# A change to a kernel

A Trainium2 kernel in Tile for eight cores. Each change is traced through the code before it is run; then its result is given, and at the end why.

## The inputs

From the reference program:

~~~python
kernel_name = 'mk_conv_preact_d1_conv_nhwc256_868303'
_drawn_inputs = setup_float32
def setup_float32(seed: int = 0):
    np.random.seed(seed)
    _w = jnp.asarray
    def _rec_inputs():
        import jax
        import jax.numpy as jnp
        _gk = jax.random.key(0)
        x = 7.22e-05 + 1 * jax.random.normal(jax.random.fold_in(_gk, 1), (32, 32, 32, 256), jnp.float32)
        return x
    x = _rec_inputs()
    def _L0_conv_setup():
        import jax, jax.numpy as jnp
        import numpy as np
        C = 256
        key = jax.random.key(0)
        ks = jax.random.split(key, 9)
        B, H, W = (32, 32, 32)
        s = C ** (-0.5)
        inputs = jax.random.normal(ks[0], (B, H, W, C), jnp.float32)
        Wq = jax.random.normal(ks[1], (C, C), jnp.float32) * s
        Wk = jax.random.normal(ks[2], (C, C), jnp.float32) * s
        Wv = jax.random.normal(ks[3], (C, C), jnp.float32) * s
        Wo = jax.random.normal(ks[4], (C, C), jnp.float32) * s
        bq = jnp.zeros((C,), jnp.float32)
        bk = jnp.zeros((C,), jnp.float32)
        bv = jnp.zeros((C,), jnp.float32)
        bo = jnp.zeros((C,), jnp.float32)
        return {'inputs': inputs, 'Wq': Wq, 'bq': bq, 'Wk': Wk, 'bk': bk, 'Wv': Wv, 'bv': bv, 'Wo': Wo, 'bo': bo}
    _L0_conv_all = _L0_conv_setup()
    _L0_conv_in = {k: v for k, v in _L0_conv_all.items() if k in ('Wq', 'bq', 'Wk', 'bk', 'Wv', 'bv', 'Wo', 'bo', )}
    del _L0_conv_all
    return {
        "x": x,
        "L0_conv_Wq": _L0_conv_in["Wq"],
        "L0_conv_bq": _L0_conv_in["bq"],
        "L0_conv_Wk": _L0_conv_in["Wk"],
        "L0_conv_bk": _L0_conv_in["bk"],
        "L0_conv_Wv": _L0_conv_in["Wv"],
        "L0_conv_bv": _L0_conv_in["bv"],
        "L0_conv_Wo": _L0_conv_in["Wo"],
        "L0_conv_bo": _L0_conv_in["bo"],
    }
def setup_float32(seed=0):
    import zlib
    import numpy as np
    out = dict(_drawn_inputs(seed))
    spreads = {'L0_conv_bq': (0.0, 0.8),
     'L0_conv_bk': (0.0, 0.8),
     'L0_conv_bv': (0.0, 0.1),
     'L0_conv_bo': (0.0, 0.1)}
    factors = {}
    for name, (base, spread) in spreads.items():
        noise = np.random.default_rng([zlib.crc32(name.encode()), seed]).standard_normal(out[name].shape)
        drawn = base * np.exp(spread * noise) if base else spread * noise
        out[name] = jnp.asarray(drawn.astype(out[name].dtype))
    for name, factor in factors.items():
        out[name] = (out[name] * factor).astype(out[name].dtype)
    return out
def setup_inputs():
    return {k: jnp.asarray(v).astype(jnp.bfloat16) for k, v in setup_float32(0).items()}
~~~

## The kernel

This version passes the check below.

~~~python
from contextlib import ExitStack
import concourse.bass as bass
import concourse.tile as tile
from concourse import mybir
from concourse.kernels.custom_comms import collective
from concourse.libnrt import (
    PhysicalAddress,
    get_dma_mask_from_physical,
    logical_to_physical_core_id,
)
F32 = mybir.dt.float32
BF16 = mybir.dt.bfloat16
ALU = mybir.AluOpType
ACT = mybir.ActivationFunctionType
ET = mybir.EngineType
N_CORES = 8
B = 4
C = 256
T = 1024
VW = 264
QT = 256
NQ = B * T // 128
DEN_LO, DEN_HI = 1e-25, 1e25
PIECES = [(0, 0, 8), (1, 0, 4), (1, 4, 4), (2, 0, 4), (2, 4, 2), (2, 6, 1), (2, 7, 1)] + [
    (3, j, 1) for j in range(8)]
SOLO = len(PIECES) - 2
UNITS = [(b, q, QT) for b in range(B) for q in range(0, T, QT)][:-1] + [
    (B - 1, T - QT, QT // 2), (B - 1, T - QT // 2, QT // 2)]
def input_shard_spec():
    return {"x": (("core_a", "core_b", "hbm"), None, None, None)}
def _phys(arm, rank):
    base = arm.logical - arm.logical % 8
    return logical_to_physical_core_id(base + rank, arm.node_id_4 & 1, trn_type="TRN2")
def kernel(tc, ins, outs):
    nc = tc.nc
    x, out = ins["x"], outs[0]
    x_rows = x[:, :, :, :].rearrange("b h w c -> b (h w) c")
    x_d = x_rows.rearrange("b (j p) c -> b p j c", p=128)
    out_d = out[:, :, :, :].rearrange("b h w c -> b (h w) c").rearrange(
        "(r b) (j p) c -> b p r j c", b=B, p=128)
    with ExitStack() as es:
        const = es.enter_context(tc.sbuf_pool(name="const", bufs=1))
        big = es.enter_context(tc.sbuf_pool(name="big", bufs=1))
        work = es.enter_context(tc.sbuf_pool(name="work", bufs=2))
        ppool = es.enter_context(tc.sbuf_pool(name="ppool", bufs=3))
        small = es.enter_context(tc.sbuf_pool(name="small", bufs=4))
        ps_s = es.enter_context(tc.psum_pool(name="ps_s", bufs=4))
        ps_o = es.enter_context(tc.psum_pool(name="ps_o", bufs=2))
        ps_p = es.enter_context(tc.psum_pool(name="ps_p", bufs=2))
        xn_all = big.tile([128, B, 8, C], BF16, name="xn_all")
        xT_all = big.tile([128, B, 2, T], BF16, name="xT_all")
        xn = [xn_all[:, b, :, :] for b in range(B)]
        xT = [xT_all[:, b, :, :] for b in range(B)]
        wq = const.tile([128, 2, C], BF16, name="wq")
        wk = const.tile([128, 2, C], BF16, name="wk")
        wv = const.tile([128, 2, C], BF16, name="wv")
        wo = const.tile([128, 2, C], BF16, name="wo")
        bqc = const.tile([128, 2], BF16, name="bqc")
        bvc = const.tile([128, 2], BF16, name="bvc")
        bor = const.tile([1, C], BF16, name="bor")
        for i in range(4):
            nc.sync.dma_start(out=xn[0][:, 2 * i:2 * i + 2, :], in_=x_d[0][:, 2 * i:2 * i + 2, :])
        for t, nm in ((wq, "L0_conv_Wq"), (wk, "L0_conv_Wk"), (wv, "L0_conv_Wv"), (wo, "L0_conv_Wo")):
            nc.sync.dma_start(out=t[:], in_=ins[nm][:, :].rearrange("(k p) c -> p k c", p=128))
        with nc.allow_non_contiguous_dma(reason="256 bias values, one per partition"):
            nc.sync.dma_start(out=bqc[:], in_=ins["L0_conv_bq"][:].rearrange("(e p) -> p e", p=128))
            nc.sync.dma_start(out=bvc[:], in_=ins["L0_conv_bv"][:].rearrange("(e p) -> p e", p=128))
        nc.sync.dma_start(out=bor[:], in_=ins["L0_conv_bo"][None, :])
        for b in range(1, B):
            nc.sync.dma_start_transpose(out=xT[b], in_=x_rows[b])
        for b in range(1, B):
            nc.sync.dma_start(out=xn[b], in_=x_d[b])
        es.enter_context(tc.manual_schedule(engines={ET.PE, ET.DVE, ET.Activation, ET.Pool}))
        warm = const.tile([128, 128], BF16, name="warm")
        nc.vector.memset(warm[:], 0.0)
        ident = const.tile([128, 128], BF16, name="ident")
        nc.gpsimd.memset(ident[:], 1.0)
        nc.gpsimd.affine_select(out=ident[:], in_=ident[:], pattern=[[-1, 128]], base=0,
                                channel_multiplier=1, compare_op=ALU.is_equal, fill=0.0)
        gmat = const.tile([128, 16, 8], F32, name="gmat")
        nc.gpsimd.memset(gmat[:], 1.0 / 8.0)
        nc.gpsimd.affine_select(out=gmat[:], in_=gmat[:], pattern=[[-8, 16], [0, 8]], base=0,
                                channel_multiplier=1, compare_op=ALU.is_ge, fill=0.0)
        nc.gpsimd.affine_select(out=gmat[:], in_=gmat[:], pattern=[[8, 16], [0, 8]], base=7,
                                channel_multiplier=-1, compare_op=ALU.is_ge, fill=0.0)
        gmat0 = const.tile([128, 16, 8], F32, name="gmat0")
        nc.gpsimd.tensor_scalar(gmat0[:], gmat[:], 1.0 / T, None, ALU.mult)
        ones = const.tile([128, 128], BF16, name="ones")
        nc.vector.memset(ones[:], 1.0)
        mhalf = const.tile([128, 2], F32, name="mhalf")
        nc.vector.memset(mhalf[:], -0.5)
        vt = [big.tile([128, 8, VW], BF16, name=f"vt{i}") for i in range(2)]
        for v in vt:
            nc.vector.memset(v[:, :, C:C + 1], 1.0)
        mm = const.tile([128, 2, C], BF16, name="mm")
        wp = const.tile([128, 2, C], BF16, name="wp")
        mm0 = const.tile([128, 2, C], BF16, name="mm0")
        wp0 = const.tile([128, 2, C], BF16, name="wp0")
        rstd0 = const.tile([128, 2], F32, name="rstd0")
        ucol = const.tile([128, 2], F32, name="ucol")
        bb = const.tile([128, C], F32, name="bb")
        bvs = const.tile([128, 2, 128], BF16, name="bvs")
        wT = {}
        def evac(eng, out, in_):
            (nc.scalar.copy if eng is nc.scalar else eng.tensor_copy)(out=out, in_=in_)
        def w_transpose(nm, w, eng, pool=(ps_o, "o")):
            t = const.tile([128, 2, C], BF16, name=f"w{nm}T")
            pt = pool[0].tile([128, 2, C], BF16, name="pt", tag=pool[1])
            for e in range(2):
                for k in range(2):
                    nc.tensor.transpose(pt[:, e, k * 128:(k + 1) * 128],
                                        w[:, k, e * 128:(e + 1) * 128], ident[:])
            evac(eng, t[:], pt[:])
            wT[nm] = t
        def w_product(dst, lt, rt, engs, pool=(ps_o, "o")):
            for c in range(2):
                pm = pool[0].tile([128, C], F32, name="pm", tag=pool[1])
                for e in range(2):
                    nc.tensor.matmul(pm[:], lhsT=lt[:, e, c * 128:(c + 1) * 128],
                                     rhs=rt[:, e, :], start=(e == 0), stop=(e == 1))
                evac(engs[c], dst[:, c, :], pm[:])
        def u_col():
            pu = ps_p.tile([128, 2], F32, name="pu", tag="p")
            for c in range(2):
                for e in range(2):
                    nc.tensor.matmul(pu[:, c:c + 1], lhsT=wT["k"][:, e, c * 128:(c + 1) * 128],
                                     rhs=bqc[:, e:e + 1], start=(e == 0), stop=(e == 1))
            evac(nc.scalar, ucol[:], pu[:])
        def b_row():
            pbb = ps_o.tile([128, C], F32, name="pbb", tag="o")
            for e in range(2):
                nc.tensor.matmul(pbb[:], lhsT=bvs[:, e, :], rhs=wo[:, e, :], start=(e == 0), stop=False)
            nc.tensor.matmul(pbb[:], lhsT=ones[0:1, :], rhs=bor[:], start=False, stop=True)
            nc.vector.tensor_copy(out=bb[:], in_=pbb[:])
        def group(pg, mv, mat, rstd):
            nc.tensor.matmul(pg.rearrange("p a b -> p (a b)"), lhsT=mat[:].rearrange("p a b -> p (a b)"),
                             rhs=mv[:].rearrange("p a b -> p (a b)"), start=True, stop=True)
            g = small.tile([128, 2], F32, name="g")
            nc.vector.tensor_copy(out=g[:], in_=pg[:, :, 0])
            var = small.tile([128, 2], F32, name="var")
            ng = small.tile([128, 2], F32, name="ng")
            nc.vector.tensor_scalar(ng[:], pg[:, :, 0], -1.0, None, ALU.mult)
            for k in range(2):
                nc.vector.scalar_tensor_tensor(var[:, k:k + 1], g[:, k:k + 1], ng[:, k:k + 1], pg[:, k, 1:2],
                                               ALU.mult, ALU.add)
            nc.vector.tensor_scalar(var[:], var[:], 1e-5, 1e-5, ALU.add, ALU.max)
            nc.gpsimd.tensor_tensor(rstd[:], var[:], mhalf[:], ALU.pow)
            return g, ng
        def normalise(b, g, rstd, cols, k):
            nc.vector.tensor_scalar(xT[b][:, k, cols], xT[b][:, k, cols], g[:, k:k + 1], rstd[:, k:k + 1],
                                    ALU.subtract, ALU.mult)
        halves = [slice(0, 512), slice(512, 1024)]
        stats = {}
        def norm_stats(b, k):
            if k == 0:
                stats[b] = small.tile([128, 2, 2, 6], F32, name="st"), small.tile([128, 2, 2], F32, name="mv")
            st, mv = stats[b]
            for h in range(2):
                nc.vector.bn_stats(out=st[:, k, h, :], in_=xT[b][:, k, halves[h]])
            nc.vector.bn_aggr(out=mv[:, k, :], in_=st[:, k, :, :].rearrange("p a b -> p (a b)"))
            if k:
                sq = small.tile([128, 2], F32, name="sq")
                nc.vector.tensor_tensor(sq[:], mv[:, :, 0], mv[:, :, 0], ALU.mult)
                nc.vector.tensor_tensor(mv[:, :, 1], mv[:, :, 1], sq[:], ALU.add)
        def norm_apply(b):
            pg = ps_p.tile([128, 2, 2], F32, name="pg", tag="p")
            rstd = small.tile([128, 2], F32, name="rstd")
            g, _ = group(pg[:], stats[b][1], gmat, rstd)
            for k in range(2):
                normalise(b, g, rstd, slice(0, T), k)
        tT = {}
        def proj_t(b, c, cols, on_dve=False, pool=(ps_p, "p")):
            t = tT[b]
            n = cols.stop - cols.start
            p = pool[0].tile([128, 512], F32, name="pt2", tag=pool[1])
            for k in range(2):
                nc.tensor.matmul(p[:, 0:n], lhsT=(mm if b else mm0)[:, k, c * 128:(c + 1) * 128],
                                 rhs=xT[b][:, k, cols], start=(k == 0), stop=(k == 1))
            if b:
                nc.scalar.activation(out=t[:, c, cols], in_=p[:, 0:n], func=ACT.Identity, bias=ucol[:, c:c + 1])
            elif on_dve:
                nc.vector.tensor_scalar(t[:, c, cols], p[:, 0:n], ucol[:, c:c + 1], rstd0[:, c:c + 1],
                                        ALU.add, ALU.mult)
            else:
                nc.scalar.activation(out=t[:, c, cols], in_=p[:, 0:n], func=ACT.Identity, bias=ur[:, c:c + 1],
                                     scale=rstd0[:, c:c + 1])
        def proj_v(b, jj):
            v = vt[b % 2]
            p = ps_p.tile([128, 2, C], F32, name="pv", tag="p")
            for i in range(2):
                j = 2 * jj + i
                for k in range(2):
                    nc.tensor.matmul(p[:, i, :], lhsT=xT[b][:, k, j * 128:(j + 1) * 128],
                                     rhs=(wp if b else wp0)[:, k, :], start=(k == 0), stop=(k == 1))
            nc.vector.tensor_tensor(v[:, 2 * jj:2 * jj + 2, 0:C], p[:],
                                    bb[:].unsqueeze(1).broadcast_to([128, 2, C]), ALU.add)
        pT = {}
        def scores(u, part):
            b, q, w = UNITS[u]
            ms = 512 // w
            if part == 0:
                pT[u] = ppool.tile([128, 8, w], BF16, name="pT", tag="pT")
            p = ps_s.tile([128, ms, w], F32, name="ps", tag="ps")
            for i in range(ms):
                m = ms * part + i
                for k in range(2):
                    nc.tensor.matmul(p[:, i, :], lhsT=xT[b][:, k, m * 128:(m + 1) * 128],
                                     rhs=tT[b][:, k, q:q + w], start=(k == 0), stop=(k == 1))
            nc.scalar.activation(out=pT[u][:, ms * part:ms * (part + 1), :], in_=p[:], func=ACT.Exp, scale=1.0 / 16.0)
        recv = [big.tile([128, N_CORES, nj, C], BF16, name=f"recv{i}") for i, (_, _, nj) in enumerate(PIECES)]
        y = [r[:, 0, :, :] for r in recv]
        y_at = {8 * b + j + d: (i, d) for i, (b, j, nj) in enumerate(PIECES) for d in range(nj)}
        rinv = const.tile([128, NQ], F32, name="rinv")
        def attend(u, i):
            b, q, _ = UNITS[u]
            p = ps_o.tile([128, C + 1], F32, name="po", tag="o")
            for m in range(8):
                nc.tensor.matmul(p[:], lhsT=pT[u][:, m, i * 128:(i + 1) * 128],
                                 rhs=vt[b % 2][:, m, 0:C + 1], start=(m == 0), stop=(m == 7))
            j = q // 128 + i
            n = 8 * b + j
            piece, d = y_at[n]
            r = rinv[:, n:n + 1]
            nc.vector.reciprocal(out=r, in_=p[:, C:C + 1])
            nc.vector.scalar_tensor_tensor(y[piece][:, d, :], p[:, 0:C], r, xn[b][:, j, :],
                                           ALU.mult, ALU.add)
            return piece if d == PIECES[piece][2] - 1 else None
        flag = const.tile([128, 1], BF16, name="flag")
        flags = const.tile([128, N_CORES, 1], BF16, name="flags")
        unsafe = const.tile([1, 1], mybir.dt.int32, name="unsafe")
        def check_send():
            kept = const.tile([128, NQ], F32, name="kept")
            same = const.tile([128, NQ], F32, name="same")
            nc.vector.tensor_scalar(kept[:], rinv[:], 1.0 / DEN_HI, 1.0 / DEN_LO, ALU.max, ALU.min)
            with nc.allow_low_precision("counts up to 32"):
                nc.vector.scalar_tensor_tensor(same[:], kept[:], 1.0, rinv[:], ALU.mult, ALU.is_equal,
                                               accum_out=flag[:])
            cc = state["cc"]
            cc.remote_dma_broadcast_einops(flags[:], flag[:], remote_sem=cc.sems[-1], repeat="R p f -> S p R f")
        def check_recv():
            cc = state["cc"]
            cc.wait_inc(cc.sems[-1], 16, acquire=[flags[:]])
            pf = ps_o.tile([1, N_CORES], F32, name="pf", tag="o")
            nc.tensor.matmul(pf[:], lhsT=ones[:, 0:1], rhs=flags[:, :, 0], start=True, stop=True)
            count = small.tile([1, 1], F32, name="count")
            nc.vector.reduce_sum(out=count[:], in_=pf[:], axis=mybir.AxisListType.X)
            nc.vector.tensor_scalar(unsafe[:], count[:], float(N_CORES * 128 * NQ), None, ALU.not_equal)
            return nc.values_load(unsafe[0:1, 0:1])
        y_all = nc.dram_tensor("y_all", [B * T, C], BF16)
        g_all = nc.dram_tensor("g_all", [N_CORES * B * T, C], BF16)
        def exact():
            v = vt[0]
            for k in range(2):
                nc.vector.tensor_scalar(xT[0][:, k, :], xT[0][:, k, :], rstd0[:, k:k + 1], None, ALU.mult)
            with tc.For_i(0, B) as b:
                with tc.For_i(0, 8) as n:
                    p = ps_p.tile([128, C], F32, name="pv", tag="p")
                    for k in range(2):
                        nc.tensor.matmul(p[:], lhsT=xT_all[:, bass.ds(b, 1), k, bass.ds(n * 128, 128)].rearrange("p a c -> p (a c)"), rhs=wp[:, k, :],
                                         start=(k == 0), stop=(k == 1))
                    nc.vector.tensor_tensor(v[:, bass.ds(n, 1), 0:C].rearrange("p a c -> p (a c)"), p[:], bb[:],
                                            ALU.add)
                with tc.For_i(0, 8) as n:
                    tt = small.tile([128, 2, 128], BF16, name="tt", bufs=1)
                    p = ps_p.tile([128, 2, 128], F32, name="pt2", tag="p")
                    for c in range(2):
                        for k in range(2):
                            nc.tensor.matmul(p[:, c, :], lhsT=mm[:, k, c * 128:(c + 1) * 128],
                                             rhs=xT_all[:, bass.ds(b, 1), k, bass.ds(n * 128, 128)].rearrange("p a c -> p (a c)"), start=(k == 0), stop=(k == 1))
                        nc.vector.tensor_scalar(tt[:, c, :], p[:, c, :], ucol[:, c:c + 1], None, ALU.add)
                    p = [ps_s.tile([128, 512], F32, name="ps", tag="ps") for _ in range(2)]
                    top = small.tile([128, 2], F32, name="top")
                    for h in range(2):
                        for k in range(2):
                            nc.tensor.matmul(p[h][:], lhsT=tt[:, k, :],
                                             rhs=xT_all[:, bass.ds(b, 1), k, h * 512:(h + 1) * 512].rearrange("p a c -> p (a c)"),
                                             start=(k == 0), stop=(k == 1))
                        nc.vector.reduce_max(out=top[:, h:h + 1], in_=p[h][:], axis=mybir.AxisListType.X)
                    low = small.tile([128, 1], F32, name="low")
                    nc.vector.tensor_scalar(low[:], top[:, 0:1], top[:, 1:2], -1.0 / 16.0, ALU.max, ALU.mult)
                    pp = ppool.tile([128, 8, QT], BF16, name="pT")
                    for h in range(2):
                        nc.scalar.activation(out=pp[:, 2 * h:2 * h + 2, :],
                                             in_=p[h][:].rearrange("p (a c) -> p a c", c=QT),
                                             func=ACT.Exp, bias=low[:], scale=1.0 / 16.0)
                    row = pp[:].rearrange("p a b -> p (a b)")
                    pt = ps_p.tile([128, T], BF16, name="px", tag="p")
                    for m in range(8):
                        nc.tensor.transpose(pt[:, m * 128:(m + 1) * 128], row[:, m * 128:(m + 1) * 128], ident[:])
                    nc.vector.tensor_copy(out=row[:, T:2 * T], in_=pt[:])
                    po = ps_o.tile([128, C + 1], F32, name="po", tag="o")
                    for m in range(8):
                        nc.tensor.matmul(po[:], lhsT=row[:, T + m * 128:T + (m + 1) * 128],
                                         rhs=v[:, m, 0:C + 1], start=(m == 0), stop=(m == 7))
                    r = small.tile([128, 1], F32, name="r")
                    nc.vector.reciprocal(out=r[:], in_=po[:, C:C + 1])
                    yy = small.tile([128, C], BF16, name="yy", bufs=1)
                    nc.vector.scalar_tensor_tensor(yy[:], po[:, 0:C], r[:], xn_all[:, bass.ds(b, 1), bass.ds(n, 1), :].rearrange("p b a c -> p (b a c)"), ALU.mult, ALU.add)
                    nc.gpsimd.dma_start(out=y_all[bass.ds(n * 128 + b * T, 128), :], in_=yy[:])
            collective(tc, "AllGather", ALU.bypass, groups, [y_all[:, :]], [g_all[:, :]])
            nc.gpsimd.dma_start(out=out[:, :, :, :].rearrange("b h w c -> (b h w) c"), in_=g_all[:, :])
        groups = [list(range(N_CORES))]
        near, far = range(1, 4), range(4, 8)
        state = {"stack": ExitStack()}
        def ship(i):
            if i == 0:
                state["cc"] = state["stack"].enter_context(tc.collective(
                    replica_groups=groups, shared_outs=[r[:, 1:, :, :] for r in recv] + [flags[:]],
                    sems=2 * len(PIECES) - SOLO + 2))
            cc = state["cc"]
            b, j, nj = PIECES[i]
            sem = {r: cc.sems[i if i < SOLO else 2 * i - SOLO + (r in far)] for r in range(1, 8)}
            for arm in tc.SwitchCoreId([ET.Pool, ET.SP] + [ET.Activation] * (i >= SOLO), n=256):
                rank = arm.logical % 8
                if rank:
                    dst = _phys(arm, 0)
                    pa = PhysicalAddress.from_phys(dst, node_id=arm.node_id_4)
                    cc.remote_dma(recv[i][:, rank, :, :].rearrange("p a b -> p (a b)"),
                                  y[i].rearrange("p a b -> p (a b)"),
                                  remote_sem=sem[rank], local_sem=cc.sems[-2], pid=pa.pnc, routing_id=pa.rid,
                                  dma_engine_mask=get_dma_mask_from_physical(arm.pa.phys, dst))
                else:
                    if i == 0:
                        cc.wait_entry_barrier(synchronizes=[recv[0][:, 1:, :, :]])
                    if i >= SOLO:
                        nc.scalar.dma_start(out=out_d[b][:, 0, j:j + nj, :], in_=y[i])
                    for ranks in (range(1, 8),) if i < SOLO else (near, far):
                        total = sum(bin(get_dma_mask_from_physical(_phys(arm, r), arm.pa.phys)).count("1")
                                    for r in ranks)
                        cc.wait_inc(sem[ranks[0]], total, acquire=[recv[i][:, ranks[0]:ranks[-1] + 1, :, :]])
                        if i < SOLO:
                            ranks = range(N_CORES)
                        if nj > 2:
                            for r in ranks:
                                nc.sync.dma_start(out=out_d[b][:, r, j:j + nj, :], in_=recv[i][:, r, :, :])
                        else:
                            for d in range(nj):
                                nc.sync.dma_start(out=out_d[b][:, ranks[0]:ranks[-1] + 1, j + d, :],
                                                  in_=recv[i][:, ranks[0]:ranks[-1] + 1, d, :])
        def sent():
            cc = state["cc"]
            for arm in tc.SwitchCoreId([ET.Pool], n=256):
                if arm.logical % 8:
                    mask = get_dma_mask_from_physical(arm.pa.phys, _phys(arm, 0))
                    cc.wait_inc(cc.sems[-2], bin(mask).count("1") * len(PIECES),
                                acquire_for_writing=y, block_collective=True)
        pw = ps_o.tile([128, 128], F32, name="pw", tag="o")
        for i in range(18):
            nc.tensor.matmul(pw[:], lhsT=warm[:], rhs=warm[:], start=True, stop=True)
        gr = [ps_p.tile([128, 512], F32, name="gr", tag="p") for _ in range(2)]
        for j in range(8):
            for k in range(2):
                xk = xn[0][:, j, k * 128:(k + 1) * 128]
                nc.tensor.matmul(gr[k][:, 0:128], lhsT=xk, rhs=xk, start=(j == 0), stop=False)
                nc.tensor.matmul(gr[k][:, 128:129], lhsT=xk, rhs=ones[:, 0:1], start=False, stop=(j == 7))
        mv0 = small.tile([128, 2, 2], F32, name="mv0")
        junk = small.tile([128, 128], F32, name="junk", bufs=1)
        for k in range(2):
            nc.vector.scalar_tensor_tensor(junk[:], gr[k][:, 0:128], 1.0, ident[:], ALU.mult, ALU.mult,
                                           accum_out=mv0[:, k, 1:2])
            nc.vector.tensor_copy(out=mv0[:, k, 0:1], in_=gr[k][:, 128:129])
        px = {}
        def x_transpose(h, k, pool):
            px[h, k] = pool[0].tile([128, 512], BF16, name="px", tag=pool[1])
            for j in range(4):
                nc.tensor.transpose(px[h, k][:, j * 128:(j + 1) * 128],
                                    xn[0][:, 4 * h + j, k * 128:(k + 1) * 128], ident[:])
        def centre(h, k):
            if k:
                nc.vector.tensor_scalar(xT[0][:, k, halves[h]], px[h, k][:], g[:, k:k + 1], None, ALU.subtract)
            else:
                nc.scalar.activation(out=xT[0][:, k, halves[h]], in_=px[h, k][:], func=ACT.Identity,
                                     bias=ng[:, k:k + 1])
        def x_scale(dst, src, k, eng):
            if eng is nc.scalar:
                nc.scalar.activation(out=dst[:, k, :], in_=src[:, k, :], func=ACT.Identity, scale=rstd0[:, k:k + 1])
            else:
                eng.tensor_scalar(dst[:, k, :], src[:, k, :], rstd0[:, k:k + 1], None, ALU.mult)
        s_pool, o_pool, p_pool = (ps_s, "ps"), (ps_o, "o"), (ps_p, "p")
        w_transpose("q", wq, nc.scalar)
        w_transpose("k", wk, nc.scalar)
        x_transpose(0, 1, s_pool)
        nc.gpsimd.tensor_copy(out=bvs[:], in_=bvc[:].unsqueeze(2).broadcast_to([128, 2, 128]))
        g, ng = group(gr[0][:, 256:260].rearrange("p (a b) -> p a b", a=2), mv0, gmat0, rstd0)
        w_transpose("v", wv, nc.scalar)
        x_transpose(0, 0, s_pool)
        centre(0, 1)
        w_product(mm, wT["q"], wT["k"], (nc.scalar, nc.vector), s_pool)
        centre(0, 0)
        u_col()
        x_transpose(1, 1, o_pool)
        x_transpose(1, 0, o_pool)
        w_product(wp, wT["v"], wo, (nc.vector, nc.vector), p_pool)
        x_scale(mm0, mm, 0, nc.scalar)
        x_scale(mm0, mm, 1, nc.vector)
        ur = small.tile([128, 2], F32, name="ur")
        nc.vector.tensor_tensor(ur[:], ucol[:], rstd0[:], ALU.mult)
        centre(1, 1)
        centre(1, 0)
        for k in range(2):
            x_scale(wp0, wp, k, nc.gpsimd)
        tT[0] = work.tile([128, 2, T], BF16, name="tT")
        quarters = [slice(0, 256), slice(256, 512)]
        for cols, pool in zip(quarters + halves[1:], (s_pool, s_pool, p_pool)):
            for c in range(2):
                proj_t(0, c, cols, c == 1, pool)
            if cols is quarters[1]:
                b_row()
        for i in range(4):
            scores(0, i)
            proj_v(0, i)
        def attend_ship(u, i):
            piece = attend(u, i)
            if piece is not None:
                ship(piece)
        last = B * T // QT - 2
        for u in range(last):
            b, q = divmod(u, B)
            nxt = b + 1 < B
            for i in range(2):
                scores(u + 1, 2 * i)
                if nxt and q == 1 and i == 1:
                    norm_apply(b + 1)
                if u + 1 == last and i == 1:
                    break
                scores(u + 1, 2 * i + 1)
                if nxt and q >= 2:
                    if q == 2 and i == 0:
                        tT[b + 1] = work.tile([128, 2, T], BF16, name="tT")
                    for e in range(2):
                        if q == 2:
                            proj_t(b + 1, e, halves[i])
                        else:
                            proj_v(b + 1, 2 * i + e)
                attend_ship(u, i)
                if nxt and q == 0:
                    norm_stats(b + 1, i)
        pieces = []
        for s, a in (((last, 3), (last - 1, 1)), (None, (last, 0)), ((last + 1, 0), (last, 1)),
                     ((last + 1, 1), None), ((last + 2, 0), None), ((last + 2, 1), None),
                     (None, (last + 1, 0)), (None, (last + 2, 0))):
            if a is not None:
                pieces.append(attend(*a))
            if s is not None:
                scores(*s)
            if s is None or s[0] < last + 1 or s == (last + 2, 1):
                for piece in pieces:
                    ship(piece)
                pieces = []
        check_send()
        sent()
        bad = check_recv()
        state["stack"].close()
        with tc.If(bad != 0, preferred_fallthrough_block=False):
            exact()
~~~

## The check

Each version is built for the chip and then run in the instruction-level simulator with its race detector on. The run must end, and the outputs must be finite and agree with the reference within bounds. A version can fail by a data race, a semaphore race, a deadlock, NaN or inf, wrong values, a read of memory that it has not written, or a refusal by the build. The simulator fills memory that was never written with NaN and refuses most reads of bytes that still belong to an earlier tile. Tile gives a tile its slot at its first write; tiles of one tag take their slots in the order in which the code first writes them, while other ready work may be reordered; a deadlock over slots is found when the kernel is built. The race detector takes semaphore waits and drains, with what follows from them, as order. Queue order serves between TensorE's matmuls and transposes, except in the row-tile case below; on another engine it does not order a compute instruction's write after an earlier compute instruction's read, whatever the distance. It also counts as data races, when nothing orders them, two engines on one PSUM bank and 32-partition quadrant, reads included; two matmuls from different row tiles of one tiling mode into one bank and quadrant; and two Pool instructions in which different Q7 cores both read or both write the same 16 partitions, the cores being counted from each operand's start partition. A wait on an engine's compute instruction covers its earlier compute instructions. Most reads of SBUF or PSUM bytes last written under another tensor's name are refused, padding included.

## Change 1, to the kernel above

~~~diff
--- before.py
+++ after.py
@@ -57,7 +57,7 @@
         wo = const.tile([128, 2, C], BF16, name="wo")
         bqc = const.tile([128, 2], BF16, name="bqc")
         bvc = const.tile([128, 2], BF16, name="bvc")
-        bor = const.tile([1, C], BF16, name="bor")
+        bor = const.tile([128, C], BF16, name="bor")
         for i in range(4):
             nc.sync.dma_start(out=xn[0][:, 2 * i:2 * i + 2, :], in_=x_d[0][:, 2 * i:2 * i + 2, :])
         for t, nm in ((wq, "L0_conv_Wq"), (wk, "L0_conv_Wk"), (wv, "L0_conv_Wv"), (wo, "L0_conv_Wo")):
@@ -65,7 +65,7 @@
         with nc.allow_non_contiguous_dma(reason="256 bias values, one per partition"):
             nc.sync.dma_start(out=bqc[:], in_=ins["L0_conv_bq"][:].rearrange("(e p) -> p e", p=128))
             nc.sync.dma_start(out=bvc[:], in_=ins["L0_conv_bv"][:].rearrange("(e p) -> p e", p=128))
-        nc.sync.dma_start(out=bor[:], in_=ins["L0_conv_bo"][None, :])
+        nc.sync.dma_start(out=bor[:], in_=ins["L0_conv_bo"][None, :].broadcast_to([128, C]))
         for b in range(1, B):
             nc.sync.dma_start_transpose(out=xT[b], in_=x_rows[b])
         for b in range(1, B):
@@ -112,13 +112,15 @@
                                         w[:, k, e * 128:(e + 1) * 128], ident[:])
             evac(eng, t[:], pt[:])
             wT[nm] = t
-        def w_product(dst, lt, rt, engs, pool=(ps_o, "o")):
+        def w_product(lt, rt, pool=(ps_o, "o")):
+            out = []
             for c in range(2):
                 pm = pool[0].tile([128, C], F32, name="pm", tag=pool[1])
                 for e in range(2):
                     nc.tensor.matmul(pm[:], lhsT=lt[:, e, c * 128:(c + 1) * 128],
                                      rhs=rt[:, e, :], start=(e == 0), stop=(e == 1))
-                evac(engs[c], dst[:, c, :], pm[:])
+                out.append(pm)
+            return out
         def u_col():
             pu = ps_p.tile([128, 2], F32, name="pu", tag="p")
             for c in range(2):
@@ -129,9 +131,8 @@
         def b_row():
             pbb = ps_o.tile([128, C], F32, name="pbb", tag="o")
             for e in range(2):
-                nc.tensor.matmul(pbb[:], lhsT=bvs[:, e, :], rhs=wo[:, e, :], start=(e == 0), stop=False)
-            nc.tensor.matmul(pbb[:], lhsT=ones[0:1, :], rhs=bor[:], start=False, stop=True)
-            nc.vector.tensor_copy(out=bb[:], in_=pbb[:])
+                nc.tensor.matmul(pbb[:], lhsT=bvs[:, e, :], rhs=wo[:, e, :], start=(e == 0), stop=(e == 1))
+            nc.vector.tensor_tensor(bb[:], pbb[:], bor[:], ALU.add)
         def group(pg, mv, mat, rstd):
             nc.tensor.matmul(pg.rearrange("p a b -> p (a b)"), lhsT=mat[:].rearrange("p a b -> p (a b)"),
                              rhs=mv[:].rearrange("p a b -> p (a b)"), start=True, stop=True)
@@ -347,18 +348,30 @@
         pw = ps_o.tile([128, 128], F32, name="pw", tag="o")
         for i in range(18):
             nc.tensor.matmul(pw[:], lhsT=warm[:], rhs=warm[:], start=True, stop=True)
-        gr = [ps_p.tile([128, 512], F32, name="gr", tag="p") for _ in range(2)]
-        for j in range(8):
-            for k in range(2):
-                xk = xn[0][:, j, k * 128:(k + 1) * 128]
-                nc.tensor.matmul(gr[k][:, 0:128], lhsT=xk, rhs=xk, start=(j == 0), stop=False)
-                nc.tensor.matmul(gr[k][:, 128:129], lhsT=xk, rhs=ones[:, 0:1], start=False, stop=(j == 7))
+        gr = ps_p.tile([128, 512], F32, name="gr", tag="p")
+        sm = ps_p.tile([128, 512], F32, name="sm", tag="p")
         mv0 = small.tile([128, 2, 2], F32, name="mv0")
+        xsq = small.tile([128, 8, 128], BF16, name="xsq", bufs=1)
         junk = small.tile([128, 128], F32, name="junk", bufs=1)
-        for k in range(2):
-            nc.vector.scalar_tensor_tensor(junk[:], gr[k][:, 0:128], 1.0, ident[:], ALU.mult, ALU.mult,
-                                           accum_out=mv0[:, k, 1:2])
-            nc.vector.tensor_copy(out=mv0[:, k, 0:1], in_=gr[k][:, 128:129])
+        def total(col, lhsT, first=False, final=False):
+            nc.tensor.matmul(sm[:, col:col + 1], lhsT=lhsT, rhs=ones[:, 0:1], start=first, stop=final)
+        def squares(i):
+            for j in (2 * i, 2 * i + 1):
+                total(1, xsq[:, j, :], final=(j == 7))
+        for i in range(4):
+            pair = xn[0][:, 2 * i:2 * i + 2, 0:128]
+            nc.vector.tensor_tensor(xsq[:, 2 * i:2 * i + 2, :], pair, pair, ALU.mult)
+            for j in (2 * i, 2 * i + 1):
+                total(0, xn[0][:, j, 0:128], first=(j == 0))
+                xk = xn[0][:, j, 128:256]
+                nc.tensor.matmul(gr[:, 0:128], lhsT=xk, rhs=xk, start=(j == 0), stop=(j == 7))
+                total(2, xk)
+            if i:
+                squares(i - 1)
+        squares(3)
+        nc.vector.scalar_tensor_tensor(junk[:], gr[:, 0:128], 1.0, ident[:], ALU.mult, ALU.mult,
+                                       accum_out=mv0[:, 1, 1:2])
+        nc.scalar.copy(out=mv0[:].rearrange("p a b -> p (a b)")[:, 0:3], in_=sm[:, 0:3])
         px = {}
         def x_transpose(h, k, pool):
             px[h, k] = pool[0].tile([128, 512], BF16, name="px", tag=pool[1])
@@ -372,40 +385,41 @@
                 nc.scalar.activation(out=xT[0][:, k, halves[h]], in_=px[h, k][:], func=ACT.Identity,
                                      bias=ng[:, k:k + 1])
         def x_scale(dst, src, k, eng):
-            if eng is nc.scalar:
-                nc.scalar.activation(out=dst[:, k, :], in_=src[:, k, :], func=ACT.Identity, scale=rstd0[:, k:k + 1])
-            else:
-                eng.tensor_scalar(dst[:, k, :], src[:, k, :], rstd0[:, k:k + 1], None, ALU.mult)
+            eng.tensor_scalar(dst[:, k, :], src[:, k, :], rstd0[:, k:k + 1], None, ALU.mult)
         s_pool, o_pool, p_pool = (ps_s, "ps"), (ps_o, "o"), (ps_p, "p")
         w_transpose("q", wq, nc.scalar)
         w_transpose("k", wk, nc.scalar)
+        nc.gpsimd.tensor_copy(out=bvs[:], in_=bvc[:].unsqueeze(2).broadcast_to([128, 2, 128]))
+        g, ng = group(sm[:, 256:260].rearrange("p (a b) -> p a b", a=2), mv0, gmat0, rstd0)
         x_transpose(0, 1, s_pool)
-        nc.gpsimd.tensor_copy(out=bvs[:], in_=bvc[:].unsqueeze(2).broadcast_to([128, 2, 128]))
-        g, ng = group(gr[0][:, 256:260].rearrange("p (a b) -> p a b", a=2), mv0, gmat0, rstd0)
-        w_transpose("v", wv, nc.scalar)
         x_transpose(0, 0, s_pool)
         centre(0, 1)
-        w_product(mm, wT["q"], wT["k"], (nc.scalar, nc.vector), s_pool)
         centre(0, 0)
+        pm = w_product(wT["q"], wT["k"], s_pool)
+        evac(nc.scalar, mm[:, 0, :], pm[0][:])
+        evac(nc.vector, mm[:, 1, :], pm[1][:])
+        w_transpose("v", wv, nc.scalar)
         u_col()
         x_transpose(1, 1, o_pool)
-        x_transpose(1, 0, o_pool)
-        w_product(wp, wT["v"], wo, (nc.vector, nc.vector), p_pool)
-        x_scale(mm0, mm, 0, nc.scalar)
+        x_transpose(1, 0, p_pool)
+        x_scale(mm0, mm, 0, nc.vector)
         x_scale(mm0, mm, 1, nc.vector)
         ur = small.tile([128, 2], F32, name="ur")
         nc.vector.tensor_tensor(ur[:], ucol[:], rstd0[:], ALU.mult)
         centre(1, 1)
         centre(1, 0)
-        for k in range(2):
-            x_scale(wp0, wp, k, nc.gpsimd)
         tT[0] = work.tile([128, 2, T], BF16, name="tT")
         quarters = [slice(0, 256), slice(256, 512)]
         for cols, pool in zip(quarters + halves[1:], (s_pool, s_pool, p_pool)):
             for c in range(2):
                 proj_t(0, c, cols, c == 1, pool)
             if cols is quarters[1]:
+                pm = w_product(wT["v"], wo)
+                for k in range(2):
+                    nc.scalar.activation(out=wp0[:, k, :], in_=pm[k][:], func=ACT.Identity, scale=rstd0[:, k:k + 1])
                 b_row()
+        for k in range(2):
+            evac(nc.scalar, wp[:, k, :], pm[k][:])
         for i in range(4):
             scores(0, i)
             proj_v(0, i)
~~~

### Trace

1. Hunks, in order.
 - `bor` becomes `[128, C]` BF16 in `const`, loaded from a broadcast source.
 - `w_product` loses its evacuations. It returns two live PSUM tiles `pm` from `pool`, by default `(ps_o, "o")`.
 - `b_row` drops the ones-row matmul. DVE adds `bor` to `pbb` (tag "o").
 - Statistics: `gr` becomes one tile, `sm` a second, both tag "p". `xsq` is new in `small`, 2 KiB. Column 0 of channel half 0 and the two sums go through `sm[:, 0:3]`.
 - `x_scale` is DVE only. `group` uses `sm[:, 256:260]`. `x_transpose(1, 0)` moves to tag "p".
 - The `wp` product moves into the `proj_t` loop, with `wp0` scaled straight from PSUM. `b_row` follows it, and `wp` is copied after the loop.

2. `bor`. The DMA source has partition step 0, and a source may repeat. The destination names each element once. `nc.vector.tensor_tensor(bb[:], pbb[:], bor[:], ALU.add)` has one PSUM input and one SBUF input, within the limit of one PSUM tensor input. The load precedes the read under the name `bor`. The value is Wo·bv + bo on every row, as before. Closed.

3. Statistics layout. `mv0` flattened is [sum0, sq0, sum1, sq1]. `sm` columns 0, 1, 2 hold the sum of half 0, the squares of half 0 and the sum of half 1; the ACT copy fills 0:3. `accum_out=mv0[:, 1, 1:2]` fills element 3. All four are written before `group` multiplies by `gmat0`.

4. Do the three columns of `sm` lose partial sums through a second start? Trip i=0: `total(0, ..., first=True)` for j=0 clears the bank's bits and writes column 0. Then `total(2, xk)` has no start, finds clear bits in column 2 and overwrites. For j=1 both accumulate. Trip i=1 ends with `squares(0)`: column 1 has clear bits, so j=0 overwrites and j=1 adds. Trip i=3 ends with `squares(2)`, and `squares(3)` closes with `final` at j=7. For these three columns exactly one start is issued in that bank, the idiom that the PSUM page of the Trainium skill gives for groups on disjoint columns. `gr` is in a separate bank with its own start. Closed.

5. `group` on `sm[:, 256:260]` starts with `start=True`, which clears bits but not data. Its rhs is `mv0`, so it follows the ACT copy that reads `sm` and the DVE accumulation. Its columns are then read by DVE. No other engine touches that bank at that time. `xsq` rounds squares to BF16, but sums over 8192 values average that out. Closed.

6. Tag "p", two slots: `gr`, `sm`, `pu`, `px[1,0]`, then `pt2` for halves[1]. `pu` takes `gr`'s slot, freed by the DVE junk op. `px[1,0]` takes `sm`'s slot, freed after the `ng`/`var` reads on DVE, all traced earlier. The first halves[1] `pt2` takes `pu`'s slot, freed by the ACT copy into `ucol`; the second takes `px[1,0]`'s, freed by `centre(1, 0)` on ACT. Every release is earlier on its engine. Closed.

7. Tag "ps", four slots: `px[0,1]`, `px[0,0]`, `pm0`, `pm1`, then four quarter `pt2` tiles. `centre(0, 1)`, `centre(0, 0)` and the two `evac` calls into `mm` free them before `proj_t` is written. `mm0` is scaled from `mm` after those copies. Closed.

8. Tag "o", `ps_o` with `bufs=2`. First writes in order: `pw`, `pt` q, `pt` k, `pt` v, `px[1,1]`, then `pm0` and `pm1` of `w_product(wT["v"], wo)` (default pool), then `pbb`. Earlier ones are released: `pt` v by its ACT copy, `px[1,1]` by `centre(1, 1)`. So `pm0` and `pm1` hold both slots. Then `pbb = ps_o.tile([128, C], F32, name="pbb", tag="o")` needs a slot at its first matmul.

9. When does `pm0` free its slot? Its readers are
 `nc.scalar.activation(out=wp0[:, k, :], in_=pm[k][:], ...)`, before `b_row()`, and
 `evac(nc.scalar, wp[:, k, :], pm[k][:])`, after the whole `zip` loop.
 A release depends on all accessors, so the slot is held until the second read.

10. Can that second read run before `pbb` is written? `tc.manual_schedule(engines={ET.PE, ET.DVE, ET.Activation, ET.Pool})` puts PE and ACT under the written order. On the last `zip` trip, after `b_row()`, `proj_t(0, 0, halves[1], ...)` issues PE matmuls behind the `pbb` matmuls. Its ACT activation needs those matmuls, and stands ahead of `evac(nc.scalar, wp[:, 0, :], ...)` on ACT. The chain is: the `pbb` matmul waits for release of `pm0`; that waits for the `wp` copy on ACT; that stands behind the ACT activation of halves[1]; that waits for the PE matmuls behind `pbb`. This is a cycle. `pm1` has the same late reader, so the other slot does not help.
 Before the change the same position was safe: the `wp` product used tag "p", not "o", and `w_product` evacuated `pm` immediately, and nothing read it again.

11. Space. In bytes per partition, with 32-byte padding:
 - `big` 16384 + 16384 + 8448 + 131072 = 172288;
 - `const` about 15744;
 - `work` 8192; `ppool` 12288;
 - `small` 1280 + 384 + 256 + 1536 = 3456, before `xsq`.
 That is 211968 before the change and 214016 with `xsq`. The SBUF page of the Trainium skill gives about 208 KiB usable, 212992 bytes. The sum is therefore over by about 1 KiB, if the padding and the approximate limit hold exactly; unpadded small tiles would bring it to about 212.7 thousand, just inside. `bor` adds nothing, since a one-partition tile already reserves its bytes everywhere. This is a real possibility of a refusal, but it depends on rounding.

12. Later places. `exact()` reads `wp`, written by the late copies. `proj_v(0, i)` reads `wp0` and `bb`, both written earlier. `ur` and `rstd0` precede `proj_t`. No further fault appears.

13. Ranking. The slot cycle of steps 8 to 10 follows from the printed lines on every schedule: three live tiles on a two-slot tag, the third written before the first two get their last reads, with PE and ACT under the written order. It is found at the build. The space total is a weaker rival, because its margin is smaller than the uncertainty in padding and limit. The forecast is a deadlock over the "o" slots at `pbb`.

Verdict before the run: it deadlocks (chance of passing: 4 in 100).

### Result

The version was refused by the build.

~~~text
ValueError: Not enough space for pool "small" with 5.375 kb per partition, max_allocated=0 in MemoryType.SB. There was 4.21875 kb per partition left
Pool allocated at kernel.py:55
~~~

## Trying a fix

Step 11 found the refusal: its total of 3456 bytes for "small" plus 2048 for `xsq` is the message's 5.375 kb, against 4.21875 kb left, 4320 bytes, so 1184 are missing. A repair must place `xsq` in bytes already reserved. Steps 8 to 10 name the `pbb` slot cycle, mended too.

~~~diff
--- before.py
+++ after.py
@@ -352,5 +352,5 @@
         sm = ps_p.tile([128, 512], F32, name="sm", tag="p")
         mv0 = small.tile([128, 2, 2], F32, name="mv0")
-        xsq = small.tile([128, 8, 128], BF16, name="xsq", bufs=1)
+        xsq = ppool.tile([128, 8, 128], BF16, name="xsq", tag="pT")
         junk = small.tile([128, 128], F32, name="junk", bufs=1)
         def total(col, lhsT, first=False, final=False):
@@ -415,8 +415,8 @@
                 proj_t(0, c, cols, c == 1, pool)
             if cols is quarters[1]:
+                b_row()
                 pm = w_product(wT["v"], wo)
                 for k in range(2):
                     nc.scalar.activation(out=wp0[:, k, :], in_=pm[k][:], func=ACT.Identity, scale=rstd0[:, k:k + 1])
-                b_row()
         for k in range(2):
             evac(nc.scalar, wp[:, k, :], pm[k][:])
~~~

`small` returns to 3456 bytes, inside 4320, and `xsq` fits one of the three 4096-byte "pT" slots; its last reader `squares(3)` precedes every `scores`. With `b_row()` first, `pm[1]` waits only for the DVE read of `pbb`, and the next "o" tile, `po`, is written after the `wp` copies. The remaining risk is a fault in the new statistics or the broadcast `bor` that the refusal hid; steps 2 to 5 make that small. Chance of passing: 87 in 100.

The patched version passed the check.

The run confirms that both edits together build and pass; it was simulated, not run on a chip. Moving `xsq` to tag "pT" cures the space fault and keeps the new statistics. The try's "must" is too strict: freeing at least 1184 bytes elsewhere in SBUF would also make `small` fit. `b_row()` first removes the slot cycle of steps 8 to 10 and keeps the late `wp` copies, but no run tested that edit alone. It gives up issuing the `wp` product ahead of `pbb`; copying `wp` before `b_row()` would also serve.

## Why change 1 failed

The deciding rule comes from the message: a pool's slots must fit whole in what the other pools leave, however briefly a tile lives. Before the change `small` held 3456 bytes and fitted.

The slot cycle, which no run showed, rests on the rule that a tile holds its slot until its last accessor has finished, and on the written order that `manual_schedule` gives PE and ACT; before the change `w_product` evacuated each `pm` at once, and the `wp` product used tag "p", not "o".

On a chip. The build refuses this version, so no program exists and nothing reaches a chip.

The trace in hindsight. Step 11 found the cause, and step 13 ranked it below the slot cycle. Step 11's padded sum of 214016 against 212992 was already over, yet it was set aside: "it depends on rounding". The doubt rested on unpadded tiles and on an approximate limit, although the step itself used 32-byte padding; the message's 5.375 kb agrees with that padding. The message leaves 160 bytes less than the step's limit, so the shortfall is larger than the step's 1024.

Step 13 also did not ask whether the build gives the pools their space before it meets a slot cycle. Step 1 misdescribes `sm[:, 0:3]`, which holds the sum and the squares of half 0 and the sum of half 1, as step 3 says. Step 6 lists `gr` before `sm`, but `total(0, ...)` writes `sm` ahead of the first `gr` matmul, so `sm` takes its slot first; the releases that the step names suffice in either order.

Steps 8 to 10 look sound from the code, so the cycle is likely a second fault, but no run showed it.

To carry over. When a change adds a tile to a nearly full SBUF, total every pool that is open at the same time in bytes with padding and slot counts, and treat a sum above the limit as a refusal by the build rather than as a rounding doubt.
